# A change to a kernel

A Trainium2 kernel in raw Bass. Each change is traced through the code before it is run; then its result is given, and at the end why.

## The inputs

From the reference program:

~~~python
kernel_name = 'mk_sandwich_d2_jaxref_r8_80c9d9'
~~~

The reference program's inputs, by name, type and shape:

~~~text
L0_attn_x: float32 [4, 1024, 128]
L0_attn_w_q: float32 [128, 1024]
L0_attn_w_k: float32 [128, 1024]
L0_attn_w_v: float32 [128, 1024]
L0_attn_w_u: float32 [1024, 128]
L0_attn_b_u: float32 [128]
L0_ffn_gate_w: float32 [128, 8]
L0_ffn_gate_b: float32 [8]
L0_ffn_rw1: float32 [8, 128, 256]
L0_ffn_rb1: float32 [8, 256]
L0_ffn_rw2: float32 [8, 128, 256]
L0_ffn_rb2: float32 [8, 256]
L0_ffn_rw3: float32 [8, 256, 128]
L0_ffn_rb3: float32 [8, 128]
L0_ffn_sw1: float32 [2, 128, 256]
L0_ffn_sb1: float32 [2, 256]
L0_ffn_sw2: float32 [2, 128, 256]
L0_ffn_sb2: float32 [2, 256]
L0_ffn_sw3: float32 [2, 256, 128]
L0_ffn_sb3: float32 [2, 128]
L1_attn_norm1_w: float32 [128]
L1_attn_norm2_w: float32 [128]
L1_attn_g_wq: float32 [128, 128]
L1_attn_g_kv_down: float32 [128, 32]
L1_attn_g_k_up: float32 [32, 32]
L1_attn_g_v_up: float32 [32, 32]
L1_attn_g_wo: float32 [128, 128]
L1_attn_l_wq: float32 [128, 128]
L1_attn_l_wk: float32 [128, 32]
L1_attn_l_wv: float32 [128, 32]
L1_attn_l_wo: float32 [128, 128]
L1_ffn_norm_gamma: float32 [128]
L1_ffn_slot_norm_gamma: float32 [128]
L1_ffn_slot_embeds: float32 [8, 64, 128]
L1_ffn_w1: float32 [8, 128, 512]
L1_ffn_b1: float32 [8, 512]
L1_ffn_w2: float32 [8, 512, 128]
L1_ffn_b2: float32 [8, 128]
~~~

## The kernel

This version passes the check below. Parts that the changes do not touch are left out, as marked.

~~~python
import numpy as np
import concourse.bass as bass
from concourse import mybir
from contextlib import ExitStack
F32 = mybir.dt.float32
F32R = mybir.dt.float32r
BF16 = mybir.dt.bfloat16
U32 = mybir.dt.uint32
I32 = mybir.dt.int32
ALU = mybir.AluOpType
ACT = mybir.ActivationFunctionType
AX = mybir.AxisListType
ds = bass.ds
P = 128
BATCH, SEQ, D = 4, 1024, 128
NB = SEQ // P
NBLK = BATCH * NB
HALF = 512
LN_EPS = 1e-5
class Chain:
    def __init__(self, eng, sem, base=0):
        self.eng, self.sem, self.base, self.n = eng, sem, base, 0
# ... lines 23 to 31 left out
def layernorm_parts(dve, chain, x_of, out_of, t, count, half=0.5, apart=False):
# ... lines 33 to 61 left out
    for part in layernorm_parts(*args):
# ... lines 63 to 66 left out
class NormTiles:
    def __init__(self, ctx, nc, name):
        sb = lambda n, shape: ctx.enter_context(nc.sbuf_tensor(f"{name}_{n}", shape, F32))
        sem = lambda n: ctx.enter_context(nc.semaphore(f"{name}_{n}"))
# ... lines 71 to 75 left out
PAIRS = A_HEADS // 2
# ... lines 77 to 108 left out
OUT_SLOTS = PAIRS + 1
# ... lines 110 to 116 left out
    half = n // 4 + 1
# ... lines 118 to 141 left out
def attention_layer0(nc, g):
    with ExitStack() as ctx:
        def sb(name, shape, dt=F32):
            return ctx.enter_context(nc.sbuf_tensor("a_" + name, shape, dt))
        def pb(name, shape):
            return ctx.enter_context(nc.psum_tensor("a_" + name, shape, F32))
        def sem(name):
            sems.append(nc.alloc_semaphore(name="a_" + name))
            return sems[-1]
# ... lines 151 to 161 left out
        first = [sb(f"first{c}", [P, 2, HALF]) for c in range(2)]
        ring = [sb(f"ring{i}", [P, 2, HALF]) for i in range(RING)]
        outT = sb("outT", [P, OUT_SLOTS, SEQ])
        row_inv = [sb(f"row_inv{c}", [P, HALF]) for c in range(2)]
        largest = sb("largest", [P, NB, 2])
        part_max = sb("part_max", [P, NB, 2])
        masked = [sb(f"masked{i}", [P, 2, (256, HALF)[i]], BF16) for i in range(2)]
        spread = sb("spread", [P, 4, P], F32R)
        shift = [sb(f"shift{c}", [P, HALF], F32R) for c in range(2)]
# ... lines 171 to 177 stand in the diff
        o_ps = pb("o_ps", [P, HALF])
        p_ps = pb("p_ps", [P, HALF])
        offset = norm.gap
# ... lines 181 to 188 stand in the diff
        v_done, v_kept = sem("v_done"), sem("v_kept")
        scored, exp_done, cut, added = sem("scored"), sem("exp_done"), sem("cut"), sem("added")
        maxed, max_read, max_ready = sem("maxed"), sem("max_read"), sem("max_ready")
        turned, shift_kept = sem("turned"), sem("shift_kept")
        pv_done, o_kept = sem("pv_done"), sem("o_kept")
        summed, sums_kept = sem("summed"), sem("sums_kept")
        inv_ready, out_kept = sem("inv_ready"), sem("out_kept")
        y_done, y_kept = sem("y_done"), sem("y_kept")
        offset_ready, y_normed, x_normed, residual_done = (sem(n) for n in (
            "offset_ready", "y_normed", "x_normed", "residual_done"))
        rows_of = lambda h: slice(h * A_HD, (h + 1) * A_HD)
# ... lines 200 to 203 left out
        with nc.Block() as block:
            @block.sync
            def _(sp):
                x_in = g.inputs["L0_attn_x"].rearrange("b (t p) n -> p (b t) n", p=P)
                for half in range(2):
                    blks = slice(half * NB // 2, (half + 1) * NB // 2)
                    sp.dma_start(g.x[:, blks, :], x_in[:, blks, :]).then_inc(first_x_loaded[half], 16)
                sp.dma_start(g.ident[:], g.inputs["c_ident"]).then_inc(ident_loaded, 16)
# ... lines 212 to 218 stand in the diff
                sp.wait_ge(qk_done, 4 * ALL_PAIRS)
                sp.wait_ge(v_done, NB * HALVES)
                g.mixture.load(nc, sp, g)
            @block.gpsimd
            def _(pool):
                def cut_diagonals(n, u):
                    for i, off in enumerate(diagonals(u)):
                        block_on_diagonal = probs_of(n, u)[:, :, off:off + P]
# ... lines 227 to 229 left out
                def add_up(n, u, part=None):
# ... lines 231 to 233 left out
                    if part is None:
                        pieces = [(slice(0, 2), off, q, w) for _, off, q, w in A_UNITS[u]]
                    else:
                        before += part
                        pieces = [(slice(part, part + 1), off, q, w) for _, off, q, w in A_UNITS[u]]
# ... lines 239 to 300 left out
            def _(pe):
# ... lines 302 to 306 left out
                def project(m, k):
# ... lines 308 to 320 left out
                    cols = slice(half * HALF, (half + 1) * HALF)
# ... lines 322 to 326 left out
                def project_values(half, blk):
# ... lines 328 to 341 left out
                    toks, cols = slice(blk * P, (blk + 1) * P), slice(half % 2 * HALF, (half % 2 + 1) * HALF)
# ... lines 343 to 346 left out
                def turn_input(b, c):
# ... lines 348 to 351 left out
                    else:
                        pe.wait_ge(ident_loaded, 16)
                        pe.wait_ge(norm.chain, NORM_STEPS - 4 * (1 - c))
                    for t in range(4):
                        last = pe.transpose(out[:, t * P:(t + 1) * P], x_norm[:, c * 4 + t, :], g.ident[:])
                    last.then_inc(xT_done, 1)
                def output(b, t):
                    take_shared(y_kept, 4 * b + t + 1)
                    pe.wait_ge(out_kept, 2 * PAIRS * (b + 1))
                    for i in range(2):
                        blk = 2 * t + i
                        for p in range(PAIRS):
                            rows = outT[:, (b * PAIRS + p) % OUT_SLOTS, blk * P:(blk + 1) * P]
                            for h in range(2):
                                last = pe.matmul(p_ps[rows_of(h), i * P:(i + 1) * P], rows[:, rows_of(h)], w_u[:, p, :],
                                                 start=p == 0, stop=p == PAIRS - 1)
                    last.then_inc(y_done, 1)
                def output_part(t, p):
# ... lines 370 to 373 left out
                    for i in range(2):
                        blk = 2 * t + i
                        last = pe.matmul(st_ps[t // 2][:, t % 2, i * P:(i + 1) * P],
                                         outT[:, (b * PAIRS + p) % OUT_SLOTS, blk * P:(blk + 1) * P], w_u[:, p, :],
                                         start=p == 0 and i == 0, stop=p == PAIRS - 1, skip_group_check=True)
# ... lines 379 to 410 left out
                def turn_maxima(m, c):
                    pe.wait_ge(max_ready, 2 * m + c + 1)
                    if 2 * m + c == 0:
                        pe.wait_ge(ident_kept, 1)
# ... lines 415 to 423 left out
                def score(n, u):
# ... lines 425 to 436 left out
                    for j, off, first_q, w in A_UNITS[u]:
                        keys = slice(j * P, (j + 1) * P)
                        in_chunk = slice(first_q, first_q + w)
                        cols = slice(c * HALF + first_q, c * HALF + first_q + w)
                        todo = [(k[:, keys], q[:, cols]), (k[:, keys], ql[:, cols]), (kl[:, keys], q[:, cols]),
# ... lines 442 to 447 left out
                def weigh(n, u):
# ... lines 449 to 455 left out
                    for j, off, first_q, w in A_UNITS[u]:
                        for h in range(2):
                            head = (n % 4 * 2 + h) * A_HD
                            last = pe.matmul(o_ps[rows_of(h), first_q:first_q + w],
                                             v_half[n // 4 % 2][:, j, head:head + A_HD],
                                             probs_of(n, u)[:, h, off:off + w], start=j == 0, stop=True,
                                             skip_group_check=True)
# ... lines 463 to 544 left out
            def _(act):
# ... lines 546 to 588 left out
                act.wait_ge(ident_loaded, 16)
                act.activation(ident_r[:], g.ident[:], ACT.Copy).then_inc(ident_kept, 1)
# ... lines 591 to 649 left out
            def _(dve):
                def low_projection(m, k):
                    half, qk = k // 2, IS_KEYS[k]
                    cols = slice(half * HALF, (half + 1) * HALF)
# ... lines 654 to 662 left out
                def low_input(b, c):
                    cols = slice(c * HALF, (c + 1) * HALF)
# ... lines 665 to 683 left out
                def spread_maxima(m, c):
# ... lines 685 to 688 left out
                    found = largest[:, 4 * c:4 * c + 4, :].unsqueeze(3)
                    dve.tensor_reduce(out, found, AX.X, ALU.max).then_inc(max_ready, 1)
                def invert_sums(n, c, part):
                    cols = slice(part * HALF // 2, (part + 1) * HALF // 2)
                    dve.wait_ge(sums_kept, 2 * n + c + 1)
                    dve.reciprocal(row_inv[c][:, cols], row_inv[c][:, cols]).then_inc(inv_ready, 1)
                def add_bias(b, t):
                    dve.wait_ge(y_done, 4 * b + t + 1)
                    src = p_ps[:, 0:2 * P] if b + 1 < BATCH else st_ps[t // 2][:, t % 2, 0:2 * P]
                    dve.tensor_tensor(y[:, 2 * t:2 * t + 2, :], src.rearrange("p (t n) -> p t n", t=2),
                                      b_u[:].unsqueeze(1).to_broadcast([P, 2, D]), ALU.add).then_inc(y_kept, 1)
# ... lines 700 to 726 left out
                def finished(b):
                    y_of = lambda blk: y[:, blk, :]
                    half = NB // 2
                    def residual(part):
                        blks = slice(part * half, (part + 1) * half)
# ... lines 732 to 756 left out
                low_projection(0, 1)
                dve.wait_ge(mask_loaded, 16)
                dve.wait_ge(zeroed, 7)
                read_maxima(0, 0)
                read_maxima(0, 1)
                low_projection(0, 2)
                read_maxima(0, 2)
                spread_maxima(0, 0)
# ... lines 765 to 773 stand in the diff
                        for of, k in maxima_of_phase(n, MAXES_FIRST, t):
                            read_maxima(of, k)
                        for of, k in projections_of_phase(n, LOW_IN, t):
                            low_projection(of, k)
                        for of, k in maxima_of_phase(n, MAXES_MIDDLE, t):
                            read_maxima(of, k)
                        for of, k in maxima_of_phase(n, MAXES_LAST, t):
                            read_maxima(of, k)
                        if running and t == 0:
# ... lines 783 to 820 left out
class MixtureStart:
    def __init__(self, ctx, nc, g):
        sb = lambda n, shape, dt=F32: ctx.enter_context(nc.sbuf_tensor(f"m_{n}", shape, dt))
        sem = lambda n: ctx.enter_context(nc.semaphore(f"m_{n}"))
# ... lines 825 to 835 left out
    def load(self, nc, sp, g):
        for letter, e0, n, w_sem in (("s", E_ROUTED, E_SHARED, self.sw_loaded), ("r", 0, E_ROUTED, self.rw_loaded)):
            for j in range(2):
                sp.dma_start(self.w12[:, e0:e0 + n, j, :], g.inputs[f"L0_ffn_{letter}w{j + 1}"]
                             .rearrange("e p n -> p e n")).then_inc(w_sem, 16)
        sp.dma_start(self.gate_w[:], g.inputs["L0_ffn_gate_w"]).then_inc(self.small_loaded, 16)
        sp.dma_start(self.gate_b[:], g.inputs["L0_ffn_gate_b"].partition_broadcast(P)).then_inc(self.small_loaded, 16)
        sp.dma_start(self.iota[:], g.inputs["c_iota"].partition_broadcast(P)).then_inc(self.small_loaded, 16)
        with nc.allow_non_contiguous_dma(reason="biases, one value per partition"):
            for letter, e0, n, b_sem in (("s", E_ROUTED, E_SHARED, self.sb_loaded), ("r", 0, E_ROUTED, self.rb_loaded)):
                for j in range(2):
                    src = g.inputs[f"L0_ffn_{letter}b{j + 1}"].rearrange("e (h p) -> p (e h)", p=P)
# ... lines 848 to 854 left out
class AttentionWeights:
    LOADS = 16
    def __init__(self, ctx, nc):
        sb = lambda n, shape: ctx.enter_context(nc.sbuf_tensor(f"g_{n}", shape, F32))
        both = lambda n, shape: [sb(f"{n}{i}", shape) for i in range(2)]
# ... lines 860 to 863 left out
    def load(self, sp, g, loaded):
        for layer, (wq, wk, wo, nw, rope) in enumerate((
                ("g_wq", "g_kv_down", "g_wo", "norm1_w", "c_rope_g"), ("l_wq", "l_wk", "l_wo", "norm2_w", "c_rope_l"))):
            sp.dma_start(self.w_in[layer][:, 0:D], g.inputs["L1_attn_" + wq]).then_inc(loaded, 16)
            sp.dma_start(self.w_in[layer][:, D:D + 32], g.inputs["L1_attn_" + wk]).then_inc(loaded, 16)
            sp.dma_start(self.norm_w[layer][:], g.inputs["L1_attn_" + nw].rearrange("(p a) -> p a", a=1)).then_inc(loaded, 16)
            if layer == 0:
                sp.dma_start(self.rows_of[:], g.inputs["c_rows_of"]).then_inc(loaded, 16)
                sp.dma_start(self.w_in[1][:, D + 32:D + 64], g.inputs["L1_attn_l_wv"]).then_inc(loaded, 16)
                sp.dma_start(self.w_up[:, 0:32], g.inputs["L1_attn_g_k_up"]).then_inc(loaded, 16)
                sp.dma_start(self.w_up[:, 32:64], g.inputs["L1_attn_g_v_up"]).then_inc(loaded, 16)
            sp.dma_start(self.cos[layer][:], g.inputs[rope][0].rearrange("(t p) n -> p t n", p=P)).then_inc(loaded, 16)
            sp.dma_start(self.sin[layer][:], g.inputs[rope][1].rearrange("(t p) n -> p t n", p=P)).then_inc(loaded, 16)
# ... lines 877 to 882 stand in the diff
class HeadTiles:
    ZEROED_VALUES, ZEROED = 4, 9
    def __init__(self, ctx, nc, g):
        sb = lambda n, shape, dt=F32: ctx.enter_context(nc.sbuf_tensor(f"g_{n}", shape, dt))
        sem = lambda n: ctx.enter_context(nc.semaphore(f"g_{n}"))
        self.cos, self.sin = g.weights.cos, g.weights.sin
        size = NB * QK * 4
        in_space = lambda n, shape, i: nc.alloc_sbuf_tensor_at(f"g_{n}", shape, F32, offset=g.space_at + i * size)
        self.qk, self.turned = in_space("qk", [P, NB, QK], 0), in_space("turned", [P, NB, QK], 1)
        self.part = [in_space(f"part{i}", [P, NB * QK], 2 + i) for i in range(2)]
        self.normedT = in_space("normedT", [P, SEQ], 4)
        self.latT = self.part[0][0:LAT, 0:SEQ]
        self.slots_at = (nc.sbuf_base + 31) // 32 * 32
# ... lines 896 to 901 stand in the diff
        self.squared = sem("squared")
        self.turned_ready, self.high_kept, self.slots_ready = sem("turned_ready"), sem("high_kept"), sem("slots_ready")
        self.x_filled, self.x_read_act, self.x_read_dve = sem("x_filled"), sem("x_read_act"), sem("x_read_dve")
        as_pairs = lambda t: t[:].rearrange("p t (h n two) -> p t h n two", h=QK_HEADS, two=2)
        self.even, self.odd = (as_pairs(self.qk)[:, :, :, :, c] for c in range(2))
        self.t_even, self.t_odd = (as_pairs(self.turned)[:, :, :, :, c] for c in range(2))
        self.parts = [self.part[i // 2][:, i % 2 * NB * QK // 2:(i % 2 + 1) * NB * QK // 2]
                      .rearrange("p (t h n) -> p t h n", t=NB, h=QK_HEADS) for i in range(4)]
        self.spread = lambda t: t[:].unsqueeze(2).to_broadcast([P, NB, QK_HEADS, HD // 2])
# ... lines 911 to 969 left out
    def scale_heads(self, dve, own, x):
# ... lines 971 to 973 left out
        dve.tensor_tensor(by_head, by_head, self.rs[:].unsqueeze(2).to_broadcast([P, NB * QK_HEADS, HD]),
# ... lines 975 to 983 left out
def mixture_layer0(nc, g):
    with ExitStack() as ctx:
        def sb(name, shape, dt=F32):
            return ctx.enter_context(nc.sbuf_tensor("m_" + name, shape, dt))
        def sem(name):
            return ctx.enter_context(nc.semaphore("m_" + name))
        start = g.mixture
        w12, b12, gate_w, gate_b, iota = start.w12, start.b12, start.gate_w, start.gate_b, start.iota
        w_hi, w_lo = (sb(n, [P, EXPERTS - 1, 2, HID], F32R) for n in ("w_hi", "w_lo"))
        w3 = sb("w3", [P, EXPERTS, HB, D])
        b3 = sb("b3", [EXPERTS, D])
# ... lines 995 to 1000 stand in the diff
        acc = sb("acc", [P, NBLK - NB, D])
        gates = sb("gates", [P, NBLK, EXPERTS])
        norm = NormTiles(ctx, nc, "m_norm")
        rms_sum, rms_root = sb("rms_sum", [P, NB]), sb("rms_root", [P, NB])
        lg = sb("lg", [P, NB, E_ROUTED])
        top = sb("top", [P, NB, TOP])
        idx = sb("idx", [P, NB, TOP], U32)
        idx_f = sb("idx_f", [P, NB, 2])
# ... lines 1009 to 1015 left out
        part = [sb(f"part{i}", [P, 4, D]) for i in range(2)]
        up = [ctx.enter_context(nc.psum_tensor(f"m_up{i}", [P, HALF], F32)) for i in range(UP_BANKS)]
        down = [ctx.enter_context(nc.psum_tensor(f"m_down{i}", [P, HALF], F32)) for i in range(2)]
        aux = ctx.enter_context(nc.psum_tensor("m_aux", [P, HALF], F32))
# ... lines 1020 to 1031 left out
        blocks_of = lambda b, c: slice(b * NB + c * 4, b * NB + c * 4 + 4)
        cols_of = lambda c: slice(c * HALF, (c + 1) * HALF)
# ... lines 1034 to 1037 left out
        up_bank = lambda n, j: up[(2 * n + j) % UP_BANKS]
        normed_by = lambda b, c: b * NORM_STEPS + b * (NORM_STEPS + 1) - 4 * (1 - c)
        with nc.Block() as block:
            @block.sync
            def _(sp):
                for letter, e0, n, w3_sem in (("s", E_ROUTED, E_SHARED, sw3_loaded), ("r", 0, E_ROUTED, rw3_loaded)):
                    for h in range(HB):
                        sp.dma_start(w3[:, e0:e0 + n, h, :], g.inputs[f"L0_ffn_{letter}w3"]
                                     [:, h * P:(h + 1) * P, :].rearrange("e p n -> p e n")).then_inc(w3_sem, 16)
# ... lines 1047 to 1052 stand in the diff
                    if M_ADDED[use] > 1:
                        pool.wait_ge(added, M_ADDED[use] - 1)
                    pool.tensor_tensor(out, out, term, ALU.add).then_inc(added, 1)
                pool.memset(gates[:, :, E_ROUTED:EXPERTS], 1.0 / E_SHARED).then_inc(shared_gates, 1)
                pool.wait_ge(start.rw_loaded, 2 * 16)
                for e in range(E_ROUTED):
                    pool.tensor_copy(high_of(e), w12[:, e]).then_inc(routed_hi, 1)
                roots = 0
                for s in range(M_UNITS + 1):
# ... lines 1062 to 1089 left out
            def _(pe):
                def turn_input(b, c):
# ... lines 1092 to 1096 left out
                    for t in range(4):
                        last = pe.transpose(aux[:, t * P:(t + 1) * P], x_norm[:, c * 4 + t, :], g.ident[:])
                    last.then_inc(xT_done, 1)
                def logits(b):
# ... lines 1101 to 1104 left out
                    for t in range(NB):
                        cols = slice(t * P, (t + 1) * P)
                        todo = split_passes((xT_hi[b][:, cols], xT_lo[b][:, cols]), (gate_hl[:, 0, :], gate_hl[:, 1, :]))
                        for n, (a, r) in enumerate(todo):
                            last = pe.matmul(aux[:, t * E_ROUTED:(t + 1) * E_ROUTED], a, r, start=t == 0 and n == 0,
                                             stop=n == 2, skip_group_check=True)
                    last.then_inc(lg_done, 1)
                def turn_gates(b, c):
# ... lines 1113 to 1115 left out
                    for t in range(4):
                        last = pe.transpose(aux[0:EXPERTS, t * P:(t + 1) * P], gates[:, b * NB + c * 4 + t, :], g.ident[:])
# ... lines 1118 to 1128 left out
                def fill_first(what, part):
# ... lines 1130 to 1132 left out
                    if what == "input":
                        pe.wait_ge(first_normed, 1)
                        pe.wait_ge(gatesT_kept, 2 * BATCH)
                        for t in range(4):
                            last = pe.transpose(aux[:, t * P:(t + 1) * P], g.normed[:, part * 4 + t, :], g.ident[:])
# ... lines 1138 to 1144 left out
                    else:
                        banks = [(aux[:, i * 256:i * 256 + 192], slice((2 * part + i) * P, (2 * part + i + 1) * P))
                                 for i in range(2)]
                        for out, rows in banks:
                            pe.matmul(out[:, 0:D], heads.normedT[:, rows], g.weights.w_in[0][:, 0:D], start=True, stop=True)
                        for out, rows in banks:
                            last = pe.matmul(out[:, D:], heads.latT[:, rows], g.weights.w_up[:], start=True, stop=True)
# ... lines 1152 to 1167 left out
                def lower(u):
# ... lines 1169 to 1175 left out
                    for h in range(HB):
                        pe.wait_ge(glu_done, 2 * u + h + 1)
                        for t in range(4):
                            last = pe.matmul(down[u % 2][:, t * P:(t + 1) * P], glu[u % 2][h][:, t * P:(t + 1) * P],
                                             w3[:, e, h, :], start=h == 0 and t == 0, stop=h == HB - 1,
                                             skip_group_check=True)
# ... lines 1182 to 1203 left out
            def _(act):
# ... lines 1205 to 1228 left out
                def read_first(what, part):
# ... lines 1230 to 1234 left out
                    else:
                        if part == 0:
                            act.wait_ge(heads.zeroed, heads.ZEROED_VALUES)
                        heads.keep_projection(act, 0, slice(2 * part, 2 * part + 2), aux)
# ... lines 1239 to 1264 left out
            def _(dve):
# ... lines 1266 to 1284 left out
                def norms_of_attention():
# ... lines 1286 to 1296 left out
                    def scale():
                        dve.wait_ge(root_ready, 1)
                        dve.tensor_tensor(g.normed[:], first, rms_root[:].unsqueeze(2).to_broadcast([P, NB, D]),
# ... lines 1300 to 1324 left out
                def keep_logits(b):
                    dve.wait_ge(lg_done, b + 1)
                    dve.tensor_tensor(lg[:], aux[:, 0:NB * E_ROUTED].rearrange("p (t e) -> p t e", t=NB),
                                      gate_b[:].unsqueeze(1).to_broadcast([P, NB, E_ROUTED]), ALU.add).then_inc(lg_kept, 1)
                def largest_two(b):
# ... lines 1330 to 1334 left out
                    own.did(dve.tensor_tensor(diff[:, :, 0:E_ROUTED], lg[:],
                                              largest.to_broadcast([P, NB, E_ROUTED]), ALU.subtract))
                    dve.tensor_tensor(diff[:, :, E_ROUTED:], top[:, :, 1:2], largest, ALU.subtract).then_inc(gexp_ready, 1)
                def places_of_two(b):
# ... lines 1339 to 1343 left out
                    for j in range(2):
                        own.did(dve.tensor_tensor(hot[j][:], iota[:].unsqueeze(1).to_broadcast([P, NB, E_ROUTED]),
                                                  idx_f[:, :, j:j + 1].to_broadcast([P, NB, E_ROUTED]), ALU.is_equal))
                def gates_of(b):
# ... lines 1348 to 1354 left out
                    for j in range(2):
                        own.did(dve.tensor_tensor(hot[j][:], hot[j][:],
                                                  weight[:, :, j:j + 1].to_broadcast([P, NB, E_ROUTED]), ALU.mult))
# ... lines 1358 to 1367 left out
                def weigh(u):
# ... lines 1369 to 1376 left out
                    dve.tensor_tensor(part[u % 2][:] if p else sums_of(b, c), as_blocks(down[u % 2]),
                                      gates[:, blocks_of(b, c), expert_of_unit(u)].unsqueeze(2).to_broadcast([P, 4, D]),
# ... lines 1379 to 1382 left out
                for u in range(M_UNITS):
# ... lines 1384 to 1403 left out
                    if i == EXP_AT:
                        places_of_two(b)
                    if i == EXP_AT + 1:
                        gates_of(b)
                    if ends:
                        for k in {4: (0, 1), 5: (2, 3), 6: (4,), 8: (5,), 9: (6,), 10: (7,)}.get(i, ()):
                            ends[k]()
                    if nexts:
                        for k in {11: (0, 1), 12: (2, 3), 13: (4,), 15: (5,), 16: (6,)}.get(i, ()):
# ... lines 1413 to 1418 stand in the diff
                    if b + 1 == BATCH:
                        for k in {2: (5,), 3: (6,), 4: (7,), 5: (8,), 7: (9,)}.get(i, ()):
                            firsts[k]()
                        if i in ROTATE_AT:
                            dve.wait_ge(heads.x_read_act, FIRST_COUNT["project", 3])
                            heads.rotate_on_dve(dve, own, ROTATE_AT.index(i), 0)
                        if i == 16:
                            dve.wait_ge(heads.squared, 1)
                            heads.sum_heads(dve, own)
                        if i == 17:
                            heads.guess_roots(dve, own, 0)
                            heads.better_roots(dve, own, 2)
                        if i == 18:
                            heads.better_roots(dve, own, 1)
                            heads.add_rotation(dve, 0)
                            heads.scale_heads(dve, own, 0)
                for k in range(1 + GQ):
                    if k == LOWS_BEFORE_END:
# ... lines 1437 to 1444 stand in the diff
batch_of = lambda r: r % BATCH
G_ORDER = [kb for pair in zip(range(NB // 2), reversed(range(NB))) for kb in pair]
order_of = lambda r: list(range(NB)) if is_local(r) else G_ORDER
key_block = lambda r, n: order_of(r)[n % NB]
steps_up_to = lambda r, n: r * STEPS + n + 1
def query_cols(r, kb):
    lo, hi = kb * P, min(kb * P + LOCAL_W, SEQ) if is_local(r) else SEQ
    starts = [lo] + ([HALF] if lo < HALF < hi else [])
    return [(a, min(hi, a // HALF * HALF + HALF)) for a in starts]
def units_of(r, kb):
    units = []
    for a, e in [(kb * P, min(kb * P + LOCAL_W, SEQ))] if is_local(r) else query_cols(r, kb):
        at_once = 2 if 2 * (e - a) <= HALF else 1
        units += [(j, at_once, a, e) for j in range(0, 2, at_once)]
# ... lines 1459 to 1479 left out
        for n, what, x, part in steps:
# ... lines 1481 to 1507 left out
class SoftInputs:
# ... lines 1509 to 1518 left out
    def load(self, sp, g, loaded):
        sp.dma_start(self.slot_in, g.inputs["L1_ffn_slot_embeds"].rearrange("(q e) s n -> (e s) q n", e=2)
                     ).then_inc(loaded, 16)
        for tile, name in ((self.slot_gamma, "L1_ffn_slot_norm_gamma"), (self.gamma, "L1_ffn_norm_gamma")):
            sp.dma_start(tile, g.inputs[name].partition_broadcast(P)).then_inc(loaded, 16)
        sp.dma_start(self.gamma_col, g.inputs["L1_ffn_norm_gamma"].rearrange("(p a) -> p a", a=1)).then_inc(loaded, 16)
# ... lines 1525 to 1540 left out
def layer1_attention(nc, g):
    with ExitStack() as ctx:
        def sb(name, shape, dt=F32):
            return ctx.enter_context(nc.sbuf_tensor("g_" + name, shape, dt))
        def sem(name):
            return ctx.enter_context(nc.semaphore("g_" + name))
        norm1 = NormTiles(ctx, nc, "norm1")
        both = lambda name, shape, dt=F32: [sb(f"{name}{i}", shape, dt) for i in range(2)]
        w_in, w_o, w_up, rows_of = g.weights.w_in, g.weights.w_o, g.weights.w_up, g.weights.rows_of
        heads, normed = g.heads, g.normed
# ... lines 1551 to 1559 left out
        s_ps = [ctx.enter_context(nc.psum_tensor(f"g_s_ps{i}", [P, SEQ], F32)) for i in range(2)]
        o_ps = ctx.enter_context(nc.psum_tensor("g_o_ps", [P, SEQ], F32))
        x_ps = [ctx.enter_context(nc.psum_tensor(f"g_x_ps{i}", [P, HALF], F32)) for i in range(2)]
# ... lines 1563 to 1568 left out
        cols_of = lambda half: slice(half * HALF, (half + 1) * HALF)
# ... lines 1570 to 1581 left out
        with nc.Block() as block:
# ... lines 1583 to 1630 left out
            def _(pe):
# ... lines 1632 to 1634 left out
                def turn(k, src):
                    for i in range(NB // 2):
                        last = pe.transpose(x_ps[k % 2][:, i * P:(i + 1) * P], src(i), g.ident[:])
# ... lines 1638 to 1650 left out
                def projected(k, quarter):
                    return [(x_ps[k % 2][:, i * 256:i * 256 + 192], slice((quarter * 2 + i) * P, (quarter * 2 + i + 1) * P))
                            for i in range(2)]
                def project_local(k, x, quarter):
                    x_read(pe, "input", x, 0, quarter // 2)
                    for out, rows in projected(k, quarter):
                        last = pe.matmul(out, normedT[:, rows], w_in[1][:], start=True, stop=True)
                    last.then_inc(x_filled, 1)
                def project_global(k, x, half):
                    x_read(pe, "input", x, 0, half)
                    for two in range(2):
                        bank_free(k + two)
                        for out, rows in projected(k + two, 2 * half + two):
                            pe.matmul(out[:, 0:D], normedT[:, rows], w_in[0][:, 0:D], start=True, stop=True)
                    x_read(pe, "latent", x, 0, half)
                    for two in range(2):
                        for out, rows in projected(k + two, 2 * half + two):
                            last = pe.matmul(out[:, D:], latT[:, rows], w_up[:], start=True, stop=True)
# ... lines 1669 to 1704 left out
                def score(r, n, unit):
# ... lines 1706 to 1715 left out
                    j, at_once, a, e = units_of(r, kb)[unit]
                    j += s % 2 * 2
                    for i in range(2):
                        rows = slice(i * 2 * SLOT, (i + 1) * 2 * SLOT)
                        out = s_ps[u % 2][:, i * HALF:i * HALF + at_once * (e - a)]
                        last = pe.matmul(out, kT[r % 2][s // 2][rows, kb * P:(kb + 1) * P], qT[r % 2][rows, j:j + at_once, a:e],
                                         start=True, stop=True, skip_group_check=True)
                    if not is_local(r):
                        last.then_inc(scored, 1)
# ... lines 1725 to 1735 stand in the diff
                    cols = query_cols(r, kb)
                    a, e = cols[c]
                    if is_local(r) or c:
                        pe.wait_ge(exp_done, UNITS_UP_TO[r, n])
                    else:
                        pe.wait_ge(cut, steps_up_to(r, n))
                    first = (kb == 0 and a == 0) or (a == HALF and kb == (3 if is_local(r) else 0))
                    if first and r + s:
                        pe.wait_ge(o_kept, (r * KV + s - 1) * 2 + a // HALF + 1)
                    for place in range(GQ):
                        col = a - kb * P if is_local(r) else a
                        last = pe.matmul(o_ps[place * SLOT:(place + 1) * SLOT, a:e],
                                         values[r % 2][:, kb, head_at(s, place) // GQ, :],
                                         probsT[(r * STEPS + n) % 3][:, place // 2, place % 2, col:col + e - a], start=first,
                                         stop=True, skip_group_check=True)
# ... lines 1751 to 1794 left out
            def _(act):
                def read_bank(k):
# ... lines 1797 to 1810 left out
                    else:
                        blk = i * NB // 2 + half * 2
                        heads.keep_projection(act, x, slice(blk, blk + 2), src)
                        return
                    last.then_inc(x_read_act, 1)
                def exponents(r, n):
                    step, kb = r * STEPS + n, key_block(r, n)
                    for unit, (j, at_once, a, e) in enumerate(units_of(r, kb)):
# ... lines 1819 to 1823 left out
                        out = probsT[step % 3][:, :, j:j + at_once, col:col + e - a]
                        src = s_ps[u % 2][:].rearrange("p (k n) -> p k n", k=2)[:, :, 0:at_once * (e - a)]
                        act.activation(out, src.rearrange("p k (j n) -> p k j n", j=at_once), ACT.Exp,
# ... lines 1827 to 1841 left out
            def _(dve):
                own, norm_chain = Chain(dve, chain), Chain(dve, norm1.chain)
                def read_bank(k):
# ... lines 1845 to 1858 left out
                    elif what == "project":
                        blks = slice(i * NB // 2 + half * 2, i * NB // 2 + half * 2 + 2)
# ... lines 1861 to 1864 left out
                    elif what == "back":
                        back = src[:].rearrange("p (t j s) -> p t j s", t=NB // 2, j=GQ)
                        blks = slice(half * NB // 2, (half + 1) * NB // 2)
                        own.did(dve.reciprocal(inv[:, blks, :], back[:, :, :, HD]))
                        own.settle()
                        for two in range(2):
                            head = head_at(i, 2 * two) * HD
                            last = dve.tensor_tensor(
                                att[:, blks, head:head + 2 * HD].rearrange("p t (j d) -> p t j d", j=2),
                                back[:, :, 2 * two:2 * two + 2, 0:HD],
                                inv[:, blks, 2 * two:2 * two + 2].unsqueeze(3).to_broadcast([P, NB // 2, 2, HD]), ALU.mult)
# ... lines 1876 to 1894 left out
                def scale_input(x):
                    dve.wait_ge(rs_ready, x)
                    dve.tensor_tensor(normed[:], hidden_of(x), rs_h[:].unsqueeze(2).to_broadcast([P, NB, D]),
# ... lines 1898 to 2038 left out
def soft_mixture(nc, g, out):
    with ExitStack() as ctx:
        def sb(name, shape, dt=F32):
            return ctx.enter_context(nc.sbuf_tensor("s_" + name, shape, dt))
        def sem(name):
            return ctx.enter_context(nc.semaphore("s_" + name))
        both = lambda name, shape, dt=F32: [sb(f"{name}{i}", shape, dt) for i in range(2)]
# ... lines 2046 to 2055 left out
        minus_max, sums = sb("minus_max", [P, UNITS_A + 2 * UNITS_B]), sb("sums", [P, UNITS_A + 2 * UNITS_B])
# ... lines 2057 to 2066 left out
        logits = [ctx.enter_context(nc.psum_tensor(f"s_logits{i}", [P, SEQ], F32)) for i in range(3)]
        tr = [ctx.enter_context(nc.psum_tensor(f"s_tr{i}", [P, HALF], F32)) for i in range(2)]
# ... lines 2069 to 2086 left out
        blocks_of = lambda half: slice(half * NB // 2, (half + 1) * NB // 2)
        x_of = lambda b: g.x[:, b * NB:(b + 1) * NB, :]
        with nc.Block() as block:
            @block.sync
            def _(sp):
                sp.dma_start(w1[:], g.inputs["L1_ffn_w1"].rearrange("e p n -> p e n")).then_inc(weights_loaded, 16)
                for h in range(S_HB):
                    sp.dma_start(w2[:, :, h, :], g.inputs["L1_ffn_w2"][:, h * P:(h + 1) * P, :]
                                 .rearrange("e p n -> p e n")).then_inc(weights_loaded, 16)
                with nc.allow_non_contiguous_dma(reason="biases, one value per partition"):
                    sp.dma_start(b1[:].rearrange("p e h -> p (e h)"),
                                 g.inputs["L1_ffn_b1"].rearrange("e (h p) -> p (e h)", p=P)).then_inc(weights_loaded, 16)
                    sp.dma_start(b2[:], g.inputs["L1_ffn_b2"].rearrange("e p -> p e")).then_inc(weights_loaded, 16)
# ... lines 2100 to 2115 left out
            def _(pe):
# ... lines 2117 to 2119 left out
                def turn_slots():
                    for q in range(SB):
                        last = pe.transpose(logits[0][:, q * P:(q + 1) * P], slots_n[:, q, :], g.ident[:])
                    last.then_inc(slots_turned, 1)
                def turn_input(b):
                    for half in range(2):
# ... lines 2126 to 2129 left out
                        for t in range(4):
                            last = pe.transpose(tr[k % 2][:, t * P:(t + 1) * P], xn[b % 2][:, half * 4 + t, :], g.ident[:])
# ... lines 2132 to 2152 left out
                def turn(j):
# ... lines 2154 to 2158 left out
                    for half in range(2):
                        k = T_USE_AT["unit", j, half]
                        bank_free(k)
                        for t in range(4):
# ... lines 2163 to 2166 left out
                            else:
                                last = pe.transpose(to, piece, g.ident[:])
# ... lines 2169 to 2193 left out
                def turn_experts(b):
                    k = T_USE_AT["experts", b, 0]
                    bank_free(k)
                    for q in range(SB):
                        last = pe.transpose(tr[k % 2][:, q * P:(q + 1) * P], eoT[:, q, b, :], g.ident[:])
# ... lines 2199 to 2241 left out
            def _(act):
# ... lines 2243 to 2254 left out
                def exponentials(i):
# ... lines 2256 to 2260 left out
                    for p in range(pieces):
                        cols = slice(p * SEQ // pieces, (p + 1) * SEQ // pieces)
# ... lines 2263 to 2322 left out
            def _(dve):
# ... lines 2324 to 2330 left out
                def low_input(b):
                    for half in range(2):
                        k = T_USE_AT["input", b, half]
                        cols = slice(half * HALF, (half + 1) * HALF)
# ... lines 2335 to 2347 left out
                def invert(i):
                    b, u = divmod(i, UNITS)
                    dve.wait_ge(exp_done, EXPS_UP_TO[i])
                    if BY_SLOTS(u):
# ... lines 2352 to 2354 left out
                        dve.tensor_scalar(diag[a % 2][:], g.ident[:], inv_d[:, a:a + 1], None, ALU.mult).then_inc(diag_ready, 1)
# ... lines 2356 to 2427 left out
                    keep_expert(e)
                for b in range(BATCH):
                    norm_of_mixed(b)
                    offset_of_mixed(b)
                    finish(b)
def constants():
    i = np.arange(P)
    k, q = i[:, None], np.arange(LOCAL_W)[None, :]
    def rotation(base):
# ... lines 2437 to 2446 stand in the diff
        "c_mask_qk": np.where(i[None, :] > i[:, None], -1e30, 0.0).astype(np.float32),
    }
class Shared:
    pass
def build(nc, aps, out):
    g = Shared()
    g.inputs = aps
    with ExitStack() as ctx:
        def sb(name, shape, dt=F32):
# ... lines 2456 to 2464 stand in the diff
        hidden_at = (nc.sbuf_base + 31) // 32 * 32
        g.hidden, g.normed = sb("hidden", [P, NBLK, D]), sb("normed", [P, NB, D])
        g.turned_input = [nc.alloc_sbuf_tensor_at(f"turned_input{i}", [P, SEQ], F32R, offset=hidden_at + i * SEQ * 4)
                          for i in range(4)]
        g.mixture = MixtureStart(ctx, nc, g)
        first_ctx = ctx.enter_context(ExitStack())
        g.mask_wide = first_ctx.enter_context(nc.sbuf_tensor("mask_wide", [P, HALF], F32))
        attention_layer0(nc, g)
        first_ctx.close()
        g.soft = SoftInputs(g)
        attention_ctx = ctx.enter_context(ExitStack())
        g.weights = AttentionWeights(attention_ctx, nc)
        g.heads = HeadTiles(attention_ctx, nc, g)
# ... lines 2478 to 2482 left out
def kernel(**inputs):
# ... lines 2484 to 2487 left out
    for name, a in (inputs | constants()).items():
        a = np.ascontiguousarray(a)
# ... lines 2490 to 2494 left out
~~~

## The check

Each version is built for the chip and then run in the instruction-level simulator with its race detector on. The run must end, and the outputs must be finite and agree with the reference within bounds. A version can fail by a data race, a semaphore race, a deadlock, NaN or inf, wrong values, a read of memory that it has not written, or a refusal by the build. The simulator fills memory that was never written with NaN and refuses most reads of bytes that still belong to an earlier tile.

## Change 1, to the kernel above

~~~diff
--- before.py
+++ after.py
@@ -171,7 +171,6 @@
         minus_one = sb("minus_one", [P, P], F32R)
         ident_r = sb("ident_r", [P, P], F32R)
         ones = sb("ones", [P, A_HD])
-        window = sb("window", [P, LOCAL_W])
         norm = NormTiles(ctx, nc, "a_norm")
         st_ps = [pb(f"st{i}", [P, 2, HALF]) for i in range(2)]
         mx_ps = pb("mx", [P, 2, HALF])
@@ -181,8 +180,7 @@
         raw = outT
         first_x_loaded, x_loaded = [sem(f"first_x_loaded{i}") for i in range(2)], sem("x_loaded")
         w_loaded, split_hi, split_lo, split_v = [sem(f"w_loaded{i}") for i in range(3)], sem("split_hi"), sem("split_lo"), sem("split_v")
-        ident_loaded, mask_loaded, window_loaded, ident_kept = (sem(n) for n in (
-            "ident_loaded", "mask_loaded", "window_loaded", "ident_kept"))
+        ident_loaded, mask_loaded, ident_kept = (sem(n) for n in ("ident_loaded", "mask_loaded", "ident_kept"))
         zeroed = sem("zeroed")
         xT_done, xT_hi_done, xT_lo_done = sem("xT_done"), sem("xT_hi_done"), sem("xT_lo_done")
         qk_done, qk_hi_done, qk_lo_done = sem("qk_done"), sem("qk_hi_done"), sem("qk_lo_done")
@@ -212,7 +210,6 @@
                 for n, name in ((1, "w_k"), (0, "w_q"), (2, "w_v")):
                     sp.dma_start(raw[:, n, :], g.inputs["L0_attn_" + name]).then_inc(w_loaded[n], 16)
                 sp.dma_start(g.mask_wide[:, HALF - P:HALF], g.inputs["c_mask_qk"]).then_inc(mask_loaded, 16)
-                sp.dma_start(window[:], g.inputs["c_mask_window"]).then_inc(window_loaded, 16)
                 sp.dma_start(g.x[:, NB:NBLK, :], x_in[:, NB:NBLK, :]).then_inc(x_loaded, 16)
                 sp.dma_start(w_u[:], g.inputs["L0_attn_w_u"].rearrange("(t p) n -> p t n", p=P)).then_inc(x_loaded, 16)
                 sp.dma_start(b_u[:], g.inputs["L0_attn_b_u"].partition_broadcast(P)).then_inc(x_loaded, 16)
@@ -765,9 +762,6 @@
                 low_projection(0, 3)
                 for k in range(3, 8):
                     read_maxima(0, k)
-                dve.wait_ge(window_loaded, 16)
-                dve.tensor_copy(g.ident_bf[:], g.ident[:])
-                dve.tensor_copy(g.mask_window[:], window[:])
                 for n in range(ALL_PAIRS + 1):
                     running, m = 0 <= n < ALL_PAIRS, n + 1
                     for t in range(PHASES):
@@ -877,6 +871,8 @@
             sp.dma_start(self.w_o[layer][:], g.inputs["L1_attn_" + wo]).then_inc(loaded, 16)
 QK = (HEADS + KV) * HD
 QK_HEADS = QK // HD
+WINDOW = 32
+LOCAL_W = P + WINDOW
 SLOT = 32
 REPS = SLOT // HD
 ROOT_GUESS = float(0x5F3759DF)
@@ -896,6 +892,8 @@
         self.q_slots = [sb(f"q_slots{j}", [P, NB, P], F32R) for j in range(GQ)]
         self.k_slots = sb("k_slots", [P, NB, P], F32R)
         self.values = [sb(f"values{i}", [P, NB, KV, SLOT]) for i in range(2)]
+        self.mask_halves, self.ident_halves = (ctx.enter_context(nc.sbuf_tensor(f"g_{n}_halves", [P, 2, w], BF16))
+                                               for n, w in (("mask", LOCAL_W), ("ident", P)))
         self.ssq, self.rs, self.newton = (sb(n, [P, NB * QK_HEADS]) for n in ("ssq", "rs", "newton"))
         self.zeroed = sem("zeroed")
         self.half_rot, self.rotated, self.qk_var = sem("half_rot"), sem("rotated"), sem("qk_var")
@@ -995,6 +993,8 @@
         gate_hl = sb("gate_hl", [P, 2, E_ROUTED], F32R)
         x_norm = sb("x_norm", [P, NB, D])
         heads = g.heads
+        halves_in = [sb(f"{n}_halves", [P, 2, w]) for n, w in (("mask", LOCAL_W), ("ident", P))]
+        halves_loaded = sem("halves_loaded")
         over_slots = lambda n, j: nc.alloc_sbuf_tensor_at("m_" + n, [P, SEQ], F32R, offset=heads.slots_at + j * SEQ * 4)
         xT_hi = [g.turned_input[0], over_slots("xT_hi1", 0), over_slots("xT_hi2", 1), sb("xT_hi3", [P, SEQ], F32R)]
         xT_lo = [g.turned_input[1], over_slots("xT_lo1", 2), over_slots("xT_lo2", 3), sb("xT_lo3", [P, SEQ], F32R)]
@@ -1047,6 +1047,8 @@
                 sp.dma_start(b3[0:E_ROUTED, :], g.inputs["L0_ffn_rb3"]).then_inc(b3_loaded, 16)
                 sp.dma_start(b3[E_ROUTED:EXPERTS, :], g.inputs["L0_ffn_sb3"]).then_inc(b3_loaded, 16)
                 g.weights.load(sp, g, attention_loaded)
+                for tile, name in zip(halves_in, ("c_mask_halves", "c_ident_halves")):
+                    sp.dma_start(tile[:], g.inputs[name].rearrange("c p n -> p c n")).then_inc(halves_loaded, 16)
             @block.gpsimd
             def _(pool):
                 def add(use, out, term):
@@ -1413,6 +1415,10 @@
                             nexts[k]()
                     if b == 1 and i in (17, 18):
                         scale_weights(i - 17)
+                    if b == 1 and i == 19:
+                        dve.wait_ge(halves_loaded, 2 * 16)
+                        dve.tensor_copy(heads.mask_halves[:], halves_in[0][:])
+                        dve.tensor_copy(heads.ident_halves[:], halves_in[1][:])
                     if b + 2 == BATCH:
                         for k in {17: (0, 1), 18: (2, 3), 19: (4,)}.get(i, ()):
                             firsts[k]()
@@ -1437,8 +1443,6 @@
                         weigh(M_UNITS - 1)
                     dve.wait_ge(heads.high_kept, k + 1)
                     heads.low_parts(dve, k)
-WINDOW = 32
-LOCAL_W = P + WINDOW
 STEPS = KV * NB
 ROUNDS = 2 * BATCH
 is_local = lambda r: r >= BATCH
@@ -1725,11 +1729,13 @@
                 def mask_scores(r, n):
                     kb, u = key_block(r, n), units_before(r, n)
                     _, at_once, a, e = units_of(r, kb)[0]
-                    for i in range(2):
-                        out = s_ps[u % 2][:, i * HALF:i * HALF + at_once * (e - a)]
-                        keeps = g.mask_window[:, 0:e - a].unsqueeze(1).to_broadcast([P, at_once, e - a])
-                        last = pe.matmul(out.rearrange("p (j n) -> p j n", j=at_once), g.ident_bf[:], keeps, start=False,
-                                         stop=True, skip_group_check=True)
+                    for keys in range(2):
+                        for i in range(2):
+                            rows = slice(i * 2 * SLOT, (i + 1) * 2 * SLOT)
+                            out = s_ps[u % 2][:, i * HALF:i * HALF + at_once * (e - a)]
+                            keeps = heads.mask_halves[rows, keys, 0:e - a].unsqueeze(1).to_broadcast([2 * SLOT, at_once, e - a])
+                            last = pe.matmul(out.rearrange("p (j n) -> p j n", j=at_once), heads.ident_halves[rows, keys, :],
+                                             keeps, start=False, stop=True, skip_group_check=True)
                     last.then_inc(scored, 1)
                 def weigh(r, n, c):
                     s, kb = n // NB, key_block(r, n)
@@ -2437,10 +2443,13 @@
         inv_freq = np.float32(1.0) / np.float32(base) ** (np.arange(0, HD, 2, dtype=np.float32) / np.float32(HD))
         angles = np.arange(SEQ, dtype=np.float32)[:, None] * inv_freq[None, :].astype(np.float32)
         return np.stack([np.cos(angles), np.sin(angles)]).astype(np.float32)
+    def halves(rows):
+        return np.stack([np.concatenate([part, part]) for part in np.split(rows, 2)]).astype(np.float32)
     return {
         "c_ident": np.eye(P, dtype=np.float32),
         "c_iota": np.arange(E_ROUTED, dtype=np.float32),
-        "c_mask_window": np.where((q - k >= 0) & (q - k < WINDOW), 0.0, -1e30).astype(np.float32),
+        "c_mask_halves": halves(np.where((q - k >= 0) & (q - k < WINDOW), 0.0, -1e30)),
+        "c_ident_halves": halves(np.eye(P)),
         "c_rows_of": np.stack([i // SLOT % 2 == c for c in range(2)], axis=1).astype(np.float32),
         "c_rope_g": rotation(1e6),
         "c_rope_l": rotation(1e4),
@@ -2456,9 +2465,7 @@
             return ctx.enter_context(nc.sbuf_tensor(name, shape, dt))
         g.x = sb("x", [P, NBLK, D])
         g.ident = sb("ident", [P, P])
-        g.ident_bf = sb("ident_bf", [P, P], BF16)
         g.minus_half = sb("minus_half", [P, NB])
-        g.mask_window = sb("mask_window", [P, LOCAL_W], BF16)
         space_ctx = ctx.enter_context(ExitStack())
         space_ctx.enter_context(nc.sbuf_tensor("space", [P, 6 * D * 8], F32, side="right"))
         g.space_at = nc.sbuf_top
~~~

### Trace

1. Hunks in order.
   - Layer 0 drops tile `window`, semaphore `window_loaded`, its DMA, and the DVE wait with two copies into `g.ident_bf` and `g.mask_window`.
   - `WINDOW` and `LOCAL_W` move up.
   - `HeadTiles` gains `mask_halves` [128,2,160] and `ident_halves` [128,2,128] in bf16.
   - `mixture_layer0` gains fp32 `halves_in`, semaphore `halves_loaded`, two SP DMAs, and a wait and two DVE copies at `b == 1 and i == 19`.
   - `mask_scores` becomes four 64-row matmuls into `s_ps[u % 2]`.
   - `constants` replaces `c_mask_window` by two stacked arrays.
   - `build` drops `g.ident_bf` and `g.mask_window`.

2. Removed wait. `dve.wait_ge(window_loaded, 16)` guarded the copy from `window`, and it also stood before the read of `g.ident`. Does a later DVE instruction of layer 0 lean on it? Both copies leave with it. The next instructions are `read_maxima(of, k)` and `low_projection(of, k)`, and the earlier lines already call these back to back (`for k in range(3, 8): read_maxima(0, k)`), so no spacing supplied by the copies is needed between those calls. The waits on `mask_loaded` and `zeroed` stay. The bodies of these functions are left out.

3. Removed names. The printed users of `g.mask_window` and `g.ident_bf` were the two copies, which write them, and `mask_scores`, which reads them; all three change. `c_mask_window` had one reader, the removed DMA. `LOCAL_W` is now defined at module level before any function runs, and `constants`, `HeadTiles` and `query_cols` find it there.

4. Contents of the halves. `np.split(rows, 2)` cuts 128 key rows into two parts of 64, and each part is concatenated with itself. So `c_ident_halves[c]` is [128,128] with rows 64c..64c+63 of the identity on partitions 0-63 and again on 64-127. `c_mask_halves[c]` is [128,160] in the same way. `rearrange("c p n -> p c n")` gives [128,2,160] and [128,2,128], equal to the tiles.

5. Arithmetic of `mask_scores`. For i=0, keys=0, the stationary operand is partitions 0-63 of `ident_halves[:, 0, :]`, 64 by 128, and the moving one is mask rows 0-63. The product `lhsT.T @ rhs` is the mask in output rows 0-63 and zero in 64-127. With keys=1 the rows 64-127 are added. For i=1 the partitions 64-127 hold the same copies. Each bank therefore gets the whole mask exactly once. Zero times -1e30 stays a finite zero.

6. Shapes. A local unit has e-a = 160, and 2*160 = 320 <= 512, so `at_once` is 2 and there is one unit. `out` is 320 fp32 columns from i*512, inside bank i. For kb=7 the width is 128 and `out` has 256 columns. `keeps` is [64,2,160] or [64,2,128]. Both operands are bf16 in SBUF and start at partition 0 or 64, like the operands of `score`.

7. Is the accumulation sound with four matmuls and `start=False`? `score` writes the same `out` per i with `start=True`, which sets the bits of those columns in all quadrants. The Trainium skill's PSUM page states that a matmul without `first_mm` adds where the bit is set. Nothing in `mask_scores` carries `start=True`, so neither keys trip can overwrite.

8. PSUM row tiles. Two row tiles into one bank at the same time would collide, according to the PSUM page. In `score`, rows 0-63 write bank 0 and rows 64-127 write bank 1. The new order is (keys 0, i 0) to bank 0 from rows 0-63, (0,1) to bank 1 from rows 64-127, then (1,0) to bank 0 and (1,1) to bank 1. Each bank sees one row tile throughout the scoring and masking of a unit. The pairing `rows` with `i*HALF` rules the conflict out.

9. Signalling. `last.then_inc(scored, 1)` is attached to (1,1), one increment per local unit as before. The TensorE page says MATMULs start and complete in program order, so ACT finds the other three done. Counts of `scored` do not change.

10. Who writes the bf16 tiles? SP issues two DMAs, each adding 16 to `halves_loaded`. `dve.wait_ge(halves_loaded, 2 * 16)` asks for 32, the full sum, so neither DMA can be partial. No other increment uses the name. Both DMAs follow `g.weights.load`, which has no wait, so they must land and the wait cannot hang. `attention_loaded` keeps its 16 loads.

11. Is i == 19 reached for b=1? The line `{17: (0, 1), 18: (2, 3), 19: (4,)}` for b=2 depends on the same index, and `firsts[4]` has no other printed call. The line deriving b and i is left out; the printed use supports 20 trips per batch.

12. Are the copies ordered before PE reads? They run in the mixture's `nc.Block()`, and `mask_scores` runs in `layer1_attention`'s later Block. The old copies crossed Blocks without an increment too, but that alone is not proof. Here many signalled DVE instructions, such as the final `heads.low_parts`, follow on the same strict-FIFO queue, and the Block end separates the readers. The copies cover every byte of both tiles.

13. Aliasing. `slots_at` is taken before `q_slots`. `over_slots` uses j=0..3 of 4096 bytes, 16384 in all, and `q_slots` plus `k_slots` cover (GQ+1)*4096 bytes. `head_at(i, 2 * two)` and the four places per row imply GQ=4, so the overlay ends before `values` and the halves. `hidden_at` moves down with `g.hidden` by 576 bytes.

14. Space. The halves are 640+512 = 1152 bytes, `halves_in` 1280+1024 = 2304, and 256+320 = 576 are freed: the mixture grows by 2880 bytes. The total cannot be formed because several allocations are left out. Layer 1 grows by 576.

15. Weighing. No printed line yields a fault. The riskiest new access is the read of `heads.mask_halves` with 64-row tiles; the 32-count wait before the copies, the later Block, and the row-to-bank pairing close it. What remains is the mixture's unprinted SBUF total and any unseen user of the removed tiles. The forecast is a pass.

Verdict before the run: it passes the check (chance of passing: 82 in 100).

### Result

The version passed the check. It also gave the right result on a Trainium2 chip.

## Why change 1 passed

A near version failed with a data race:

~~~text
PsumBankConflict: PSUM bank conflict (core 0): PE WRITE(g_s_ps0) and the earlier PE WRITE(g_s_ps0) both use PSUM bank 1, partitions 0-31, and nothing orders them: the earlier instruction is PE instruction #9718 and engine PE is only synchronized with PE instructions through #9708. PSUM collision: two Tensor Engine matmuls from different row tiles (stationary operands at SBUF partitions 64 and 0, tiling mode 64x128) write the same PSUM bank quadrant (partitions 0-127 and 0-127) without ordering. The PE array runs different row tiles of one tiling mode concurrently; on trn2 this is NRT error 1004 (PSUM_COLLISION) at 4 or more fp32 columns per matmul and silently wrong sums at 1-2 columns.
[cut]
~~~

From that version to this one (the hunks that bear on the fault; 8 others are left out):

~~~diff
--- before.py
+++ after.py
@@ -897,4 +893,6 @@
         self.k_slots = sb("k_slots", [P, NB, P], F32R)
         self.values = [sb(f"values{i}", [P, NB, KV, SLOT]) for i in range(2)]
+        self.mask_halves, self.ident_halves = (ctx.enter_context(nc.sbuf_tensor(f"g_{n}_halves", [P, 2, w], BF16))
+                                               for n, w in (("mask", LOCAL_W), ("ident", P)))
         self.ssq, self.rs, self.newton = (sb(n, [P, NB * QK_HEADS]) for n in ("ssq", "rs", "newton"))
         self.zeroed = sem("zeroed")
@@ -1048,4 +1048,6 @@
                 sp.dma_start(b3[E_ROUTED:EXPERTS, :], g.inputs["L0_ffn_sb3"]).then_inc(b3_loaded, 16)
                 g.weights.load(sp, g, attention_loaded)
+                for tile, name in zip(halves_in, ("c_mask_halves", "c_ident_halves")):
+                    sp.dma_start(tile[:], g.inputs[name].rearrange("c p n -> p c n")).then_inc(halves_loaded, 16)
             @block.gpsimd
             def _(pool):
@@ -1414,4 +1416,8 @@
                     if b == 1 and i in (17, 18):
                         scale_weights(i - 17)
+                    if b == 1 and i == 19:
+                        dve.wait_ge(halves_loaded, 2 * 16)
+                        dve.tensor_copy(heads.mask_halves[:], halves_in[0][:])
+                        dve.tensor_copy(heads.ident_halves[:], halves_in[1][:])
                     if b + 2 == BATCH:
                         for k in {17: (0, 1), 18: (2, 3), 19: (4,)}.get(i, ()):
@@ -1726,11 +1730,11 @@
                     kb, u = key_block(r, n), units_before(r, n)
                     _, at_once, a, e = units_of(r, kb)[0]
-                    for swapped in range(2):
-                        for half in range(2):
-                            i, rows = half ^ swapped, slice(half * 2 * SLOT, (half + 1) * 2 * SLOT)
+                    for keys in range(2):
+                        for i in range(2):
+                            rows = slice(i * 2 * SLOT, (i + 1) * 2 * SLOT)
                             out = s_ps[u % 2][:, i * HALF:i * HALF + at_once * (e - a)]
-                            keeps = g.mask_window[rows, 0:e - a].unsqueeze(1).to_broadcast([2 * SLOT, at_once, e - a])
-                            last = pe.matmul(out.rearrange("p (j n) -> p j n", j=at_once), g.ident_bf[rows, :], keeps,
-                                             start=False, stop=True, skip_group_check=True)
+                            keeps = heads.mask_halves[rows, keys, 0:e - a].unsqueeze(1).to_broadcast([2 * SLOT, at_once, e - a])
+                            last = pe.matmul(out.rearrange("p (j n) -> p j n", j=at_once), heads.ident_halves[rows, keys, :],
+                                             keeps, start=False, stop=True, skip_group_check=True)
                     last.then_inc(scored, 1)
                 def weigh(r, n, c):
@@ -2440,8 +2444,11 @@
         angles = np.arange(SEQ, dtype=np.float32)[:, None] * inv_freq[None, :].astype(np.float32)
         return np.stack([np.cos(angles), np.sin(angles)]).astype(np.float32)
+    def halves(rows):
+        return np.stack([np.concatenate([part, part]) for part in np.split(rows, 2)]).astype(np.float32)
     return {
         "c_ident": np.eye(P, dtype=np.float32),
         "c_iota": np.arange(E_ROUTED, dtype=np.float32),
-        "c_mask_window": np.where((q - k >= 0) & (q - k < WINDOW), 0.0, -1e30).astype(np.float32),
+        "c_mask_halves": halves(np.where((q - k >= 0) & (q - k < WINDOW), 0.0, -1e30)),
+        "c_ident_halves": halves(np.eye(P)),
         "c_rows_of": np.stack([i // SLOT % 2 == c for c in range(2)], axis=1).astype(np.float32),
         "c_rope_g": rotation(1e6),
~~~

The place most likely to break is the PSUM bank each 64-row tile writes in `mask_scores`. Local scores use two row tiles: `rows = slice(i * 2 * SLOT, (i + 1) * 2 * SLOT)` is partitions 0-63 for i=0 and 64-127 for i=1, and `out` starts at `i * HALF`, so tile i writes only bank i of `s_ps[u % 2]`. `score` pairs them in the same way, so over scoring and masking of a unit each bank meets one row tile.

The near version had `i, rows = half ^ swapped, slice(half * 2 * SLOT, ...)`. Its second trip sent rows 64-127 to bank 0 and rows 0-63 to bank 1, each bank just written by the other tile. The message names row tiles 64 and 0, tiling mode 64x128, both in bank 1 of `g_s_ps0`, unordered.

The rule is in the message and on the Trainium skill's PSUM page: different row tiles of one tiling mode may not write one bank × quadrant at once, and software must order them.

Keeping i tied to `rows` needs both key halves on both partition halves. `halves` supplies that by `np.concatenate([part, part])`, with `keys` choosing the half, so each bank still gets the whole mask once. The full-height matmul before the change used one 128-row tile.

The trace in hindsight. The forecast was right. Step 8 decided it: four writes in order bank 0, 1, 0, 1 from rows 0-63, 64-127, 0-63, 64-127. Step 5 showed that the mask is still summed once per bank.

Recounted: 1152 bytes of bf16 halves, 2304 bytes of `halves_in`, 576 freed, net 2880; 320 columns per local unit, 256 for the last block; 32 on `halves_loaded`. All agree.



Step 11 rested on a left-out line for i == 19, step 2 on left-out function bodies, and step 13 inferred GQ = 4. The result settles these doubts for the simulated run, along with the unformed space total and unseen users of the removed tiles. The chip run gave the right result too.

To carry over. When a matmul into PSUM is split into row tiles that start at different SBUF partitions, list the bank of every write in issue order, including the score matmuls just before, and check that no bank × quadrant meets two row tiles of one tiling mode without a wait or an explicit drain between.
